# A change to a kernel

A Trainium2 kernel in Tile for eight cores. Each change is traced through the code before it is run; then its result is given, and at the end why.

## The inputs

From the reference program:

~~~python
kernel_name = 'mk_seq_postln_d1_jaxref_r8_02c4b4'
_drawn_inputs = setup_float32
def setup_float32(seed: int=0):
    np.random.seed(seed)
    _w = jnp.asarray
    def _L0_attn_setup():
        import jax, jax.numpy as jnp
        import numpy as np
        DIM = 128
        HEADS = 16
        DIM_HEAD = DIM // HEADS
        LATENT = DIM // 4
        SCALE = DIM_HEAD ** (-0.5)
        key = jax.random.key(0)
        ks = jax.random.split(key, 8)
        B, S = (2, 256)
        init = lambda k, shape, fan_in: jax.random.normal(k, shape, jnp.float32) * fan_in ** (-0.5)
        return {'x': jax.random.normal(ks[0], (B, S, DIM), jnp.float32), 'Wq': init(ks[1], (DIM, DIM), DIM), 'bq': jnp.zeros((DIM,), jnp.float32), 'Wl': init(ks[2], (DIM, LATENT), DIM), 'bl': jnp.zeros((LATENT,), jnp.float32), 'Wk': init(ks[3], (LATENT, DIM), LATENT), 'bk': jnp.zeros((DIM,), jnp.float32), 'Wv': init(ks[4], (LATENT, DIM), LATENT), 'bv': jnp.zeros((DIM,), jnp.float32), 'Wo': init(ks[5], (DIM, DIM), DIM), 'bo': jnp.zeros((DIM,), jnp.float32)}
    _L0_attn_in = _L0_attn_setup()
    def _L0_ffn_setup():
        import jax, jax.numpy as jnp
        import numpy as np
        B, L, H, E, FF, C = (4, 256, 128, 8, 512, 2)
        key = jax.random.key(0)
        ks = jax.random.split(key, 6)
        s = 0.02
        return {'x': jax.random.normal(ks[0], (B, L, H), dtype=jnp.float32), 'Wg': jax.random.normal(ks[1], (H, E), dtype=jnp.float32) * s, 'W1': jax.random.normal(ks[2], (E, H, FF), dtype=jnp.float32) * s, 'b1': jnp.zeros((E, FF), dtype=jnp.float32), 'W2': jax.random.normal(ks[3], (E, FF, H), dtype=jnp.float32) * s, 'b2': jnp.zeros((E, H), dtype=jnp.float32)}
    _L0_ffn_in = _L0_ffn_setup()
    _d = {'L0_attn_x': _L0_attn_in['x'], 'L0_attn_Wq': _L0_attn_in['Wq'], 'L0_attn_bq': _L0_attn_in['bq'], 'L0_attn_Wl': _L0_attn_in['Wl'], 'L0_attn_bl': _L0_attn_in['bl'], 'L0_attn_Wk': _L0_attn_in['Wk'], 'L0_attn_bk': _L0_attn_in['bk'], 'L0_attn_Wv': _L0_attn_in['Wv'], 'L0_attn_bv': _L0_attn_in['bv'], 'L0_attn_Wo': _L0_attn_in['Wo'], 'L0_attn_bo': _L0_attn_in['bo'], 'L0_ffn_Wg': _L0_ffn_in['Wg'], 'L0_ffn_W1': _L0_ffn_in['W1'], 'L0_ffn_b1': _L0_ffn_in['b1'], 'L0_ffn_W2': _L0_ffn_in['W2'], 'L0_ffn_b2': _L0_ffn_in['b2']}
    _x0 = _d['L0_attn_x']
    _d['L0_attn_x'] = jax.random.normal(jax.random.fold_in(jax.random.key(0), 1), (16, 256, 128), dtype=_x0.dtype)
    del _x0
    return _d
def setup_float32(seed=0):
    import zlib
    import numpy as np
    out = dict(_drawn_inputs(seed))
    spreads = {'L0_attn_bq': (0.0, 0.436),
     'L0_attn_bl': (0.0, 0.1),
     'L0_attn_bk': (0.0, 0.8),
     'L0_attn_bv': (0.0, 0.1),
     'L0_attn_bo': (0.0, 0.1),
     'L0_ffn_b1': (0.0, 0.427),
     'L0_ffn_b2': (0.0, 0.1)}
    factors = {}
    for name, (base, spread) in spreads.items():
        noise = np.random.default_rng([zlib.crc32(name.encode()), seed]).standard_normal(out[name].shape)
        drawn = base * np.exp(spread * noise) if base else spread * noise
        out[name] = jnp.asarray(drawn.astype(out[name].dtype))
    for name, factor in factors.items():
        out[name] = (out[name] * factor).astype(out[name].dtype)
    return out
def setup_inputs():
    return {k: jnp.asarray(v).astype(jnp.bfloat16) for k, v in setup_float32(0).items()}
~~~

## The kernel

This version passes the check below.

~~~python
import numpy as np
import ml_dtypes
import concourse.bass as bass
from concourse import mybir
from concourse.libnrt import CoreAddress, get_dma_mask_from_physical, logical_to_physical_core_id
BF16 = mybir.dt.bfloat16
FP16 = mybir.dt.float16
F32 = mybir.dt.float32
ALU = mybir.AluOpType
ACTF = mybir.ActivationFunctionType
AX = mybir.AxisListType
ET = mybir.EngineType
DIM = 128
NH = 16
DH = 8
LAT = 32
E = 8
FF = 512
K_SEL = 1024
EPS = 1e-5
SCALE = DH ** -0.5
NCAND = 16
SAFE = 72.0
NITER = 6
GROUPS = [list(range(8))]
def input_shard_spec():
    return {"L0_attn_x": (("core_a", "core_b", "hbm"), None, None)}
def _consts():
    p = np.arange(128)
    ident = np.eye(128, dtype=np.float32)
    heads = (p[:, None] // DH == p[None, :] // DH).astype(np.float32)
    cbf = heads.astype(ml_dtypes.bfloat16)
    cols = []
    c = p % NCAND
    offs = [2.0 * (c + 1) / 17.0 ** (i + 1) for i in range(NITER)] + [np.zeros(128)]
    cols.append(offs[0] - 1.0)
    for i in range(NITER):
        cols.append(offs[i + 1] - offs[i])
    for i in range(NITER):
        cols += [np.full(128, 2.0 / 17.0 ** (i + 1))] * NCAND
    cf = np.stack(cols, axis=1).astype(np.float32)
    cf = np.concatenate([cf, ident], axis=1).astype(np.float32)
    c16 = (p[:, None] % NCAND == np.arange(NCAND)[None, :]).astype(np.float16)
    return cbf, np.ascontiguousarray(cf), c16
def kernel(tc, ins, outs):
    nc = tc.nc
    out = outs[0]
    x_d = ins["L0_attn_x"]
    cbf_np, cf_np, c16_np = _consts()
    cbf_d = nc.inline_tensor(cbf_np, name="k_cbf")
    cf_d = nc.inline_tensor(cf_np, name="k_cf")
    c16_d = nc.inline_tensor(c16_np, name="k_c16")
    NCF = cf_np.shape[1]
    with tc.sbuf_pool(name="w", bufs=1) as wp, tc.sbuf_pool(name="work", bufs=4) as kp, \
            tc.psum_pool(name="small", bufs=1) as smp, tc.manual_schedule(engines={ET.PE, ET.Activation, ET.DVE, ET.Pool, ET.SP}):
        a2a_in = wp.tile([128, 512], F32, name="a2a_in")
        a2a_out = wp.tile([128, 512], F32, name="a2a_out")
        tau_all = wp.tile([128, 8, 1], F32, name="tau_all")
        o_mine = [wp.tile([128, 2, 128], BF16, name=f"o_mine{b}") for b in range(2)]
        o_all = [wp.tile([128, 8, 256], BF16, name=f"o_all{b}") for b in range(2)]
        with tc.collective(replica_groups=GROUPS, shared_outs=[a2a_out[:], tau_all[:], o_all[0][:], o_all[1][:]],
                           sems=5) as cc:
            s_tau, s_a2a, s_out = cc.sems[0], cc.sems[1:3], cc.sems[3:5]
            x_sb = wp.tile([128, 4, 128], BF16, name="x_sb")
            identt = wp.tile([128, 128], BF16, name="identt")
            ident = identt[:]
            heads = wp.tile([128, 128], BF16, name="heads")
            hm = wp.tile([128, NH], F32, name="hm")
            vmask = wp.tile([128, 4], F32, name="vmask")
            wl = wp.tile([128, 128], BF16, name="wl")
            wq = wp.tile([128, 128], BF16, name="wq")
            wk = wp.tile([128, 128], BF16, name="wk")
            wv = wp.tile([128, 128], BF16, name="wv")
            bl = wp.tile([128, 1], BF16, name="bl")
            bq = wp.tile([128, 1], BF16, name="bq")
            bo = wp.tile([128, 128], BF16, name="bo")
            wo = wp.tile([128, 128], BF16, name="wo")
            cf = wp.tile([128, NCF], F32, name="cf")
            m16 = wp.tile([128, NCAND], FP16, name="m16")
            wg = wp.tile([128, E], BF16, name="wg")
            wg0 = wp.tile([128, E], BF16, name="wg0")
            w1 = wp.tile([128, E, FF], BF16, name="w1")
            w10 = wp.tile([128, E, FF], BF16, name="w10")
            w2 = wp.tile([128, E, 4, 128], BF16, name="w2")
            b2z = wp.tile([128, 4, 128], BF16, name="b2z")
            dum = wp.tile([1, 8], F32, name="dum")
            onesb = wp.tile([128, 128], BF16, name="onesb")
            km = wp.tile([128, 2, 4, 256], BF16, name="km")
            nc.gpsimd.memset(identt[:], 0.0)
            nc.gpsimd.affine_select(out=identt[:], in_=identt[:], pattern=[[-1, 128]], compare_op=ALU.not_equal,
                                    fill=1.0, base=0, channel_multiplier=1)
            nc.vector.memset(onesb[:], 1.0)
            nc.vector.memset(dum[:], 0.0)
            nc.vector.memset(wl[:, LAT:128], 0.0)
            nc.vector.memset(bl[:], 0.0)
            nc.vector.memset(bl[LAT:LAT + 1, :], 1.0)
            nc.vector.memset(wk[:], 0.0)
            nc.vector.memset(wv[:], 0.0)
            nc.vector.memset(hm[:], 1.0)
            nc.vector.memset(km[:, 0], 0.0)
            def xload(eng, b):
                eng.dma_start(out=x_sb[:, 2 * b:2 * b + 2, :], in_=x_d[b].rearrange("(p i) d -> p i d", i=2))
            xload(nc.sync, 0)
            nc.scalar.dma_start(out=wl[:, 0:LAT], in_=ins["L0_attn_Wl"][:, :])
            nc.sync.dma_start(out=wq[:], in_=ins["L0_attn_Wq"][:, :])
            nc.scalar.dma_start(out=bl[0:LAT, :], in_=ins["L0_attn_bl"][:].unsqueeze(1))
            nc.sync.dma_start(out=wk[0:LAT, :], in_=ins["L0_attn_Wk"][:, :])
            nc.sync.dma_start(out=bq[:], in_=ins["L0_attn_bq"][:].unsqueeze(1))
            nc.gpsimd.dma_start(out=wk[LAT:LAT + 1, :], in_=ins["L0_attn_bk"][:].unsqueeze(0))
            xload(nc.sync, 1)
            nc.gpsimd.affine_select(out=hm[:], in_=hm[:], pattern=[[-DH, NH]], compare_op=ALU.is_ge,
                                    fill=0.0, base=0, channel_multiplier=1)
            nc.gpsimd.affine_select(out=hm[:], in_=hm[:], pattern=[[DH, NH]], compare_op=ALU.is_ge,
                                    fill=0.0, base=DH - 1, channel_multiplier=-1)
            nc.gpsimd.dma_start(out=wv[0:LAT, :], in_=ins["L0_attn_Wv"][:, :])
            nc.gpsimd.dma_start(out=wv[LAT:LAT + 1, :], in_=ins["L0_attn_bv"][:].unsqueeze(0))
            C0 = 0
            C1 = C0 + 1 + NITER
            C2 = C1 + NITER * NCAND
            identf = cf[:, C2:C2 + 128]
            nc.scalar.activation(dum[:], dum[:], ACTF.Exp)
            gbh = wp.tile([128, 128], BF16, name="gbh")
            gb = wp.tile([128, 4, E], F32, name="gb")
            mhalf = wp.tile([128, 4], F32, name="mhalf")
            half = wp.tile([128, 1], F32, name="half")
            latT = wp.tile([128, 512], BF16, name="latT")
            vaug = wp.tile([128, 4, NH, DH + 1], BF16, name="vaug")
            ht = wp.tile([128, 4, 128], BF16, name="ht")
            nc.vector.memset(vaug[:, :, :, DH:DH + 1], 1.0)
            nc.vector.memset(ht[:, :, 0:1], 1.0)
            nc.vector.memset(bo[:], 0.0)
            nc.vector.memset(gbh[:], 0.0)
            nc.gpsimd.memset(mhalf[:], -0.5)
            nc.gpsimd.memset(half[:], 0.5)
            nc.gpsimd.memset(km[:, 1], 0.0)
            nc.gpsimd.memset(b2z[:], 0.0)
            nc.gpsimd.memset(w10[0:1, :, :], 0.0)
            nc.sync.dma_start(out=wo[:], in_=ins["L0_attn_Wo"][:, :])
            nc.sync.dma_start(out=bo[0:1, :], in_=ins["L0_attn_bo"][:].unsqueeze(0))
            nc.sync.dma_start(out=cf[:], in_=cf_d[:, :])
            nc.sync.dma_start(out=heads[:], in_=cbf_d[:, :])
            nc.sync.dma_start(out=m16[:], in_=c16_d[:, :])
            nc.sync.dma_start(out=wg[:], in_=ins["L0_ffn_Wg"][:, :])
            nc.sync.dma_start(out=wg0[:], in_=ins["L0_ffn_Wg"][0:1, :].broadcast_to([128, E]))
            W1 = ins["L0_ffn_W1"]
            nc.sync.dma_start(out=w1[0:1, :, :], in_=ins["L0_ffn_b1"][:, :].unsqueeze(0))
            for g in range(2):
                es = slice(4 * g, 4 * g + 4)
                nc.sync.dma_start(out=w1[1:128, es, :], in_=W1[es, 1:128, :].rearrange("e h f -> h e f"))
                nc.sync.dma_start(out=w10[1:128, es, :],
                                  in_=W1[es, 0:1, :].rearrange("e h f -> h e f").broadcast_to([127, 4, FF]))
            for g in range(2):
                es = slice(4 * g, 4 * g + 4)
                nc.sync.dma_start(out=w2[:, es], in_=ins["L0_ffn_W2"][es].rearrange("e (c p) h -> p e c h", p=128))
            for t in range(4):
                nc.sync.dma_start(out=b2z[8 * t:8 * t + 8, t, :], in_=ins["L0_ffn_b2"][:, :])
            xT = wp.tile([128, 512], BF16, name="xT")
            qT = wp.tile([128, 512], BF16, name="qT")
            qm = wp.tile([128, 2, 4, 256], BF16, name="qm")
            hT = wp.tile([128, 4, 128], BF16, name="hT")
            def tok(b):
                return slice(b * 256, (b + 1) * 256)
            pools = {}
            def ps_pool(tag):
                return pools.get(tag, smp)
            def warm(n, tag):
                w_ps = ps_pool(tag).tile([128, 128], F32, name="w_ps", tag=tag)
                for _ in range(n):
                    nc.tensor.matmul(w_ps[:], lhsT=onesb[:], rhs=onesb[:], start=True, stop=True)
            def proj_x(b, tag):
                t_ps = smp.tile([128, 256], BF16, name="t_ps", tag=tag)
                for i in range(2):
                    nc.tensor.transpose(t_ps[:, i * 128:(i + 1) * 128], x_sb[:, 2 * b + i, :], ident)
                nc.vector.tensor_copy(xT[:, tok(b)], t_ps[:])
            def proj_lat(b, tag):
                lat_ps = smp.tile([128, 256], F32, name="lat_ps", tag=tag)
                nc.tensor.matmul(lat_ps[:], lhsT=wl[:], rhs=xT[:, tok(b)], start=True, stop=True)
                nc.vector.tensor_scalar(latT[:, tok(b)], lat_ps[:], bl[:], None, op0=ALU.add)
            def mul_q(b, dst):
                nc.tensor.matmul(dst, lhsT=wq[:], rhs=xT[:, tok(b)], start=True, stop=True)
            def proj_q(b, dst, eng):
                if eng is nc.scalar:
                    nc.scalar.activation(qT[:, tok(b)], dst, ACTF.Identity, bias=bq[:])
                else:
                    nc.vector.tensor_scalar(qT[:, tok(b)], dst, bq[:], None, op0=ALU.add)
            def proj_k(b, dst):
                nc.tensor.matmul(dst, lhsT=wk[:], rhs=latT[:, tok(b)], start=True, stop=True)
            def rows_k(b, src, r, eng):
                rows = slice(32 * r, 32 * r + 32)
                if eng is nc.scalar:
                    nc.scalar.copy(km[rows, b, r, :], src[rows, :])
                else:
                    nc.vector.tensor_copy(km[rows, b, r, :], src[rows, :])
            def mask_q(b, v):
                nc.vector.tensor_scalar(qm[:, b, v, :], qT[:, tok(b)], vmask[:, v:v + 1], None, op0=ALU.mult)
            def proj_v(b, tag):
                v_ps = smp.tile([128, 2, 128], F32, name="v_ps", tag=tag)
                for i in range(2):
                    t = 2 * b + i
                    nc.tensor.matmul(v_ps[:, i, :], lhsT=latT[:, t * 128:(t + 1) * 128], rhs=wv[:],
                                     start=True, stop=True)
                nc.vector.tensor_copy(vaug[:, 2 * b:2 * b + 2, :, 0:DH],
                                      v_ps[:].rearrange("p t (h d) -> p t h d", h=NH))
            UNITS = [(b, jb, rp, vp) for b in range(2) for rp in range(2) for vp in range(2) for jb in range(2)]
            s_tiles, p_tiles, pvs = {}, {}, {}
            def scores(g):
                b, jb, rp, vp = UNITS[g]
                s_ps = (tp if g % 3 == 2 else up).tile([128, 2, 2, 256], F32, name="s_ps", tag="t" if g % 3 == 2 else "u")
                s_tiles[g] = s_ps
                for ri in range(2):
                    nc.tensor.matmul(s_ps[:, ri], lhsT=km[:, b, 2 * rp + ri, jb * 128:(jb + 1) * 128],
                                     rhs=qm[:, b, 2 * vp:2 * vp + 2, :], start=True, stop=True)
            def expo(g):
                pt = kp.tile([128, 2, 2, 256], BF16, name="pt")
                p_tiles[g] = pt
                nc.scalar.activation(pt[:], s_tiles.pop(g)[:], ACTF.Exp, scale=SCALE)
            def pvmul(g):
                b, jb, rp, vp = UNITS[g]
                blk = 2 * b + jb
                first = g % 8 == 0
                if first:
                    pvs[b] = smp.tile([128, 2, NH, DH + 1], F32, name="pv", tag="B" if b == 0 else "A")
                pv, pt = pvs[b], p_tiles.pop(g)
                for ri in range(2):
                    for vi in range(2):
                        h = 4 * (2 * rp + ri) + 2 * vp + vi
                        for ib in range(2):
                            nc.tensor.matmul(pv[:, ib, h, :], lhsT=pt[:, ri, vi, ib * 128:(ib + 1) * 128],
                                             rhs=vaug[:, blk, h, :], start=first, stop=(jb == 1),
                                             skip_group_check=True)
                            first = False
            ats, ys, mvs, rss, bnd_ps = {}, {}, {}, {}, {}
            at_all = wp.tile([128, 2, 2, 128], BF16, name="at_all")
            def att_norm(b, rp, n=1):
                pv, H2 = pvs[b], n * NH // 2
                hs = slice(rp * NH // 2, rp * NH // 2 + H2)
                rec = kp.tile([128, 2, H2], F32, name="rec")
                nc.vector.reciprocal(rec[:], pv[:, :, hs, DH])
                nc.vector.tensor_tensor(at_all[:, b].rearrange("p i (h d) -> p i h d", h=NH)[:, :, hs, :],
                                        pv[:, :, hs, 0:DH],
                                        rec[:].unsqueeze(3).broadcast_to([128, 2, H2, DH]), op=ALU.mult)
            def att_res(b, tag):
                yx = ps_pool(tag).tile([128, 272], F32, name="y_ps", tag=tag)
                bnd_ps[b] = yx
                y_ps = yx[:, 0:256].rearrange("p (i d) -> p i d", i=2)
                ys[b] = y_ps
                for i in range(2):
                    nc.tensor.matmul(y_ps[:, i, :], lhsT=ident, rhs=x_sb[:, 2 * b + i, :], start=(i == 0), stop=False,
                                     skip_group_check=True)
                    nc.tensor.matmul(y_ps[:, i, :], lhsT=onesb[:], rhs=bo[:], start=False, stop=False,
                                     skip_group_check=True)
            def att_T(b, tag):
                aT_ps = ps_pool(tag).tile([128, 2, 128], BF16, name="aT_ps", tag=tag)
                for i in range(2):
                    nc.tensor.transpose(aT_ps[:, i, :], at_all[:, b, i, :], ident)
                aT = kp.tile([128, 2, 128], BF16, name="aT")
                nc.vector.tensor_copy(aT[:], aT_ps[:])
                ats[b] = aT
            def att_out(b):
                aT = ats.pop(b)
                for i in range(2):
                    nc.tensor.matmul(ys[b][:, i, :], lhsT=aT[:, i, :], rhs=wo[:], start=False, stop=True,
                                     skip_group_check=True)
            def ln_stats(src, key):
                n = len(src)
                st = kp.tile([128, n, 6], F32, name="st")
                mv = kp.tile([128, n, 2], F32, name="mv")
                for i in range(n):
                    nc.vector.bn_stats(st[:, i, :], src[i])
                for i in range(n):
                    nc.vector.bn_aggr(mv[:, i, :], st[:, i, :])
                ve = kp.tile([128, n], F32, name="ve")
                nc.vector.tensor_scalar(ve[:], mv[:, :, 1], EPS, None, op0=ALU.add)
                rs = kp.tile([128, n], F32, name="rs")
                nc.gpsimd.tensor_tensor(rs[:], ve[:], mhalf[:, 0:n], op=ALU.pow)
                mvs[key], rss[key] = mv, rs
            def att_ln(b):
                ln_stats([ys[b][:, i, :] for i in range(2)], b)
            def att_ht(b):
                for i in range(2):
                    nc.vector.tensor_scalar(ht[:, 2 * b + i, 1:128], ys[b][:, i, 1:128], mvs[b][:, i, 0:1],
                                            rss[b][:, i:i + 1], op0=ALU.subtract, op1=ALU.mult)
            h0 = wp.tile([128, 4], BF16, name="h0")
            def att_h0(b):
                for i in range(2):
                    nc.vector.tensor_scalar(h0[:, 2 * b + i:2 * b + i + 1], ys[b][:, i, 0:1], mvs[b][:, i, 0:1],
                                            rss[b][:, i:i + 1], op0=ALU.subtract, op1=ALU.mult)
            def put_h0(b):
                nc.gpsimd.tensor_copy(ht[:, 2 * b:2 * b + 2, 0], h0[:, 2 * b:2 * b + 2])
            def ht_T(b, tag):
                hT_ps = ps_pool(tag).tile([128, 2, 128], BF16, name="hT_ps", tag=tag)
                for i in range(2):
                    nc.tensor.transpose(hT_ps[:, i, :], ht[:, 2 * b + i, :], ident)
                nc.vector.tensor_copy(hT[:, 2 * b:2 * b + 2, :], hT_ps[:])
            hTf = hT[:].rearrange("p t k -> p (t k)")
            def logits(b, tag):
                l_ps = ps_pool(tag).tile([128, 256], F32, name="l_ps", tag=tag)
                nc.tensor.matmul(l_ps[:], lhsT=wgr[:].rearrange("p e c -> p (e c)"), rhs=hTf[:, tok(b)],
                                 start=True, stop=True)
                nc.vector.tensor_copy(a2a_in[:, tok(b)], l_ps[:])
            lt = wp.tile([128, 4, E], F32, name="lt")
            lts = {}
            def logits_T(b):
                if b == 0:
                    lts[0] = smp.tile([128, 4, E], F32, name="lt_ps", tag="B")
                for t in (2 * b, 2 * b + 1):
                    nc.tensor.matmul(lts[0][:, t, :], lhsT=hT[:, t, :], rhs=wgp[:], start=True, stop=True)
                if b == 1:
                    nc.vector.tensor_copy(lt[:], lts[0][:])
            wgp = wp.tile([128, E], BF16, name="wgp")
            wgr = wp.tile([128, E, NCAND], BF16, name="wgr")
            w1p = wp.tile([128, E, FF], BF16, name="w1p")
            sq = wp.tile([128, E], BF16, name="sq")
            bnd2 = wp.tile([128, 1], F32, name="bnd2")
            bnd = wp.tile([128, 1], F32, name="bnd")
            off = wp.tile([128, 1 + NITER], F32, name="off")
            stp = wp.tile([128, NITER, NCAND + 1], F32, name="stp")
            def prep_gate():
                nc.vector.tensor_sub(wgp[:], wg[:], wg0[:])
                nc.vector.tensor_copy(wgr[:], wgp[:].unsqueeze(2).broadcast_to([128, E, NCAND]))
                nc.vector.tensor_mul(sq[:], wg[:], wg[:])
            def prep_norm():
                nrm = bnd_ps[0][:, 264:264 + E]
                nc.tensor.matmul(nrm, lhsT=onesb[:], rhs=sq[:], start=False, stop=True, skip_group_check=True)
                nc.vector.tensor_reduce(bnd2[:], nrm, axis=AX.X, op=ALU.max)
                nc.vector.tensor_scalar(bnd2[:], bnd2[:], 128.0 * 1.05, 1e-12, op0=ALU.mult, op1=ALU.add)
                nc.gpsimd.tensor_tensor(bnd[:], bnd2[:], half[:], op=ALU.pow)
            def prep_steps():
                nc.vector.tensor_scalar(off[:], cf[:, C0:C1], bnd[:], None, op0=ALU.mult)
                nc.vector.tensor_scalar(stp[:, :, 0:NCAND], cf[:, C1:C2].rearrange("p (i c) -> p i c", c=NCAND),
                                        bnd[:], None, op0=ALU.mult)
            def prep_w1(e):
                nc.gpsimd.tensor_sub(w1p[:, e, :], w1[:, e, :], w10[:, e, :])
            FU = [(b, e) for b in range(2) for e in range(E)]
            u_tiles, h_tiles, y2s = {}, {}, {}
            ysb = wp.tile([128, E, 4, 128], BF16, name="ysb")
            def ffn1(f, half_):
                b, e = FU[f]
                if half_ == 0 and f not in u_tiles:
                    u_tiles[f] = up.tile([128, 4, 256], F32, name="u_ps", tag="u")
                for c in (2 * half_, 2 * half_ + 1):
                    nc.tensor.matmul(u_tiles[f][:, c, :], lhsT=w1p[:, e, c * 128:(c + 1) * 128], rhs=hTf[:, tok(b)],
                                     start=True, stop=True)
            def gelu(f):
                hid = kp.tile([128, 4, 256], BF16, name="hid")
                h_tiles[f] = hid
                nc.scalar.activation(hid[:], u_tiles.pop(f)[:], ACTF.Gelu)
            def ffn2(f, i):
                b, e = FU[f]
                if i == 0:
                    y2s[f] = yp.tile([128, 2, 128], F32, name="y2", tag="y2")
                hid = h_tiles[f]
                for c in range(4):
                    nc.tensor.matmul(y2s[f][:, i, :], lhsT=hid[:, c, i * 128:(i + 1) * 128], rhs=w2[:, e, c, :],
                                     start=(c == 0), stop=(c == 3))
            def ffn_ev(f):
                b, e = FU[f]
                y2 = y2s.pop(f)
                if f in GATED and f not in EV_ACT:
                    for i in range(2):
                        nc.vector.tensor_scalar(ysb[:, e, 2 * b + i, :], y2[:, i, :], gb[:, 2 * b + i, e:e + 1],
                                                None, op0=ALU.mult)
                elif f in GATED:
                    for i in range(2):
                        nc.scalar.activation(ysb[:, e, 2 * b + i, :], y2[:, i, :], ACTF.Copy,
                                             scale=gb[:, 2 * b + i, e:e + 1])
                elif f in EV_ACT:
                    nc.scalar.copy(ysb[:, e, 2 * b:2 * b + 2, :], y2[:])
                else:
                    nc.vector.tensor_copy(ysb[:, e, 2 * b:2 * b + 2, :], y2[:])
            cmp = wp.tile([128, 512], FP16, name="cmp")
            srch = {"cand": off[:, 0:1]}
            def send_logits(b):
                inc = cc.remote_dma_broadcast_einops(a2a_out[:, tok(b)], a2a_in[:, tok(b)], remote_sem=s_a2a[b],
                                                     rearrange="R (S c) f -> S (R c) f")
                cc.wait_inc(s_a2a[b], inc, acquire=[a2a_out[:, tok(b)]])
            def search_init():
                n_ps = smp.tile([128, NCAND + 1], F32, name="n_ps", tag="A")
                nc.vector.memset(n_ps[:, NCAND:NCAND + 1], 1e9)
                srch["n"] = n_ps
            def search_first(b):
                if b == 0:
                    srch["cnt2"] = kp.tile([128, 2], FP16, name="cnt2")
                with nc.allow_low_precision(reason="counts up to 512 are exact in fp16"):
                    nc.vector.tensor_scalar(cmp[:, tok(b)], a2a_out[:, tok(b)], srch["cand"], 0.0, op0=ALU.is_ge,
                                            op1=ALU.add, accum_out=srch["cnt2"][:, b:b + 1])
                if b == 0:
                    nc.vector.tensor_add(stp[:, 0, NCAND:NCAND + 1], srch["cand"], off[:, 1:2])
            def search_count(it):
                cnt = kp.tile([128, 1], FP16, name="cnt")
                with nc.allow_low_precision(reason="counts up to 512 are exact in fp16"):
                    nc.vector.tensor_scalar(cmp[:], a2a_out[:], srch["cand"], 0.0, op0=ALU.is_ge, op1=ALU.add,
                                            accum_out=cnt[:])
                srch["cnt"] = cnt
                nc.vector.tensor_add(stp[:, it, NCAND:NCAND + 1], srch["cand"], off[:, it + 1:it + 2])
            def search_sum(it):
                parts = [srch["cnt2"][:, 0:1], srch["cnt2"][:, 1:2]] if it == 0 else [srch["cnt"][:]]
                for k, c in enumerate(parts):
                    nc.tensor.matmul(srch["n"][:, 0:NCAND], lhsT=c.broadcast_to([128, 128]), rhs=m16[:],
                                     start=(k == 0), stop=(k == len(parts) - 1))
            def search_update(it):
                ge = kp.tile([128, NCAND + 1], F32, name="ge")
                cand = kp.tile([128, 1], F32, name="cand")
                nc.vector.scalar_tensor_tensor(ge[:], srch["n"][:], float(K_SEL) - 0.5, stp[:, it, :],
                                               op0=ALU.is_ge, op1=ALU.mult, accum_out=cand[:])
                srch["cand"] = cand[:]
            def search_send():
                inc = cc.remote_dma_broadcast_einops(tau_all[:], srch["cand"], remote_sem=s_tau,
                                                     repeat="R p f -> S p R f")
                cc.wait_inc(s_tau, inc, acquire=[tau_all[:]])
            sg = wp.tile([128, 4, E], F32, name="sg")
            gT = wp.tile([128, 128], BF16, name="gT")
            zs = {}
            def gate_sig():
                nc.scalar.activation(sg[:], lt[:], ACTF.Tanh, scale=0.5)
                nc.vector.tensor_scalar(sg[:], sg[:], 0.5, 0.5, op0=ALU.mult, op1=ALU.add)
            def gates():
                gm = wp.tile([128, 4, E], F32, name="gm")
                nc.vector.tensor_tensor(gm[:], lt[:], tau_all[:].rearrange("p r f -> p (r f)").unsqueeze(1).broadcast_to([128, 4, E]), op=ALU.is_ge)
                nc.vector.tensor_tensor(gb[:], gm[:], sg[:], op=ALU.mult)
                nc.gpsimd.tensor_copy(gbh[:, 0:32].rearrange("p (t e) -> p t e", e=E), gb[:])
            def gates_T():
                gT_ps = smp.tile([128, 128], BF16, name="gT_ps", tag="A")
                nc.tensor.transpose(gT_ps[:], gbh[:], ident)
                nc.vector.tensor_copy(gT[:], gT_ps[:])
            dgs = {}
            def diag(t, e, eng):
                dg = dgp.tile([128, 128], BF16, name="dg", tag=f"dg{t}_{e}")
                dgs[t, e] = dg
                if eng == "v":
                    nc.vector.tensor_scalar(dg[:], ident, gb[:, t, e:e + 1], None, op0=ALU.mult)
                elif eng == "p":
                    nc.gpsimd.tensor_scalar(dg[:], ident, gb[:, t, e:e + 1], 1.0, op0=ALU.mult, op1=ALU.mult)
                else:
                    nc.scalar.activation(dg[:], ident, ACTF.Copy, scale=gb[:, t, e:e + 1])
            def comb_start(b, i, tag):
                if tag == "u":
                    zs[b, i] = up.tile([128, 4, 256], F32, name="z_ps", tag="u")[:, 0, 0:128]
                    first = True
                else:
                    if tag not in zs:
                        zs[tag] = smp.tile([128, 2, 128], F32, name="z_ps", tag=tag)
                        first = True
                    else:
                        first = False
                    zs[b, i] = zs[tag][:, i, :]
                nc.tensor.matmul(zs[b, i], lhsT=ident, rhs=ht[:, 2 * b + i, :], start=first, stop=False,
                                 skip_group_check=True)
            def comb_bias(b, i):
                nc.tensor.matmul(zs[b, i], lhsT=gT[:], rhs=b2z[:, 2 * b + i, :], start=False, stop=False,
                                 skip_group_check=True)
            def comb(b, i, e, last):
                t = 2 * b + i
                lhsT = ident if 8 * b + e in GATED else dgs[t, e][:]
                nc.tensor.matmul(zs[b, i], lhsT=lhsT, rhs=ysb[:, e, t, :], start=False, stop=last,
                                 skip_group_check=True)
            def final_act():
                nm = kp.tile([128, 2], F32, name="nm")
                nc.vector.tensor_scalar(nm[:], mvs["z0"][:, :, 0], -1.0, None, op0=ALU.mult)
                nb = kp.tile([128, 2], F32, name="nb")
                nc.gpsimd.tensor_tensor(nb[:], nm[:], rss["z0"][:], op=ALU.mult)
                for i in range(2):
                    nc.scalar.activation(o_mine[0][:, i, :], zs[0, i], ACTF.Identity, scale=rss["z0"][:, i:i + 1],
                                         bias=nb[:, i:i + 1])
            def final(i):
                nc.vector.tensor_scalar(o_mine[1][:, i, :], zs[1, i], mvs["z1", i][:, 0, 0:1], rss["z1", i][:],
                                        op0=ALU.subtract, op1=ALU.mult)
            def phys(arm, r):
                return logical_to_physical_core_id(arm.logical - arm.logical % 8 + r, arm.node_id_4)
            def deliver(b):
                ov = out[:, :, :].rearrange("(r b) (p i) d -> b p r (i d)", r=8, b=2, i=2)[b]
                mine = o_mine[b][:].rearrange("p t h -> p (t h)")
                engines = [ET.Pool, ET.SP] if b == 0 else [ET.Pool, ET.SP, ET.Activation]
                for arm in tc.SwitchCoreId(engines, n=512):
                    me = arm.logical % 8
                    if me == 0:
                        inc = sum(get_dma_mask_from_physical(phys(arm, r), phys(arm, 0)).bit_count()
                                  for r in range(1, 8))
                        if b == 0:
                            nc.sync.dma_start(out=ov[:, 0], in_=mine)
                            cc.wait_inc(s_out[b], inc, acquire=[o_all[b][:]])
                            nc.sync.dma_start(out=ov[:, 1:8], in_=o_all[b][:, 1:8])
                        else:
                            nc.scalar.dma_start(out=ov[:, 0], in_=mine)
                            cc.wait_inc(s_out[b], inc, acquire=[o_all[b][:]])
                            nc.sync.dma_start(out=ov[:, 1:5], in_=o_all[b][:, 1:5])
                            nc.scalar.dma_start(out=ov[:, 5:8], in_=o_all[b][:, 5:8])
                    else:
                        to = CoreAddress.from_physical(phys(arm, 0))
                        cc.remote_dma(o_all[b][:, me, :], mine, remote_sem=s_out[b], pid=to.pnc, routing_id=to.rid,
                                      dma_engine_mask=get_dma_mask_from_physical(phys(arm, me), phys(arm, 0)))
            mk = wp.tile([128, 2], F32, name="mk")
            flag = wp.tile([1, 1], mybir.dt.int32, name="flag")
            def k_max(b, src):
                nc.vector.tensor_reduce(mk[:, b:b + 1], src, axis=AX.X, op=ALU.max, apply_absolute_value=True)
            prod = wp.tile([128, 1], BF16, name="prod")
            overs = wp.tile([128, 1], BF16, name="overs")
            def bound_prod():
                mq = wp.tile([128, 1], F32, name="mq")
                nc.vector.tensor_reduce(mq[:], qT[:], axis=AX.X, op=ALU.max, apply_absolute_value=True)
                nc.vector.scalar_tensor_tensor(prod[:], mk[:, 0:1], mk[:, 1:2], mq[:], op0=ALU.max, op1=ALU.mult)
            def bound_heads():
                hs = bnd_ps[0][:, 256:257]
                nc.tensor.matmul(hs, lhsT=heads[:], rhs=prod[:], start=False, stop=True, skip_group_check=True)
                nc.vector.tensor_scalar(overs[:], hs, SAFE / SCALE, None, op0=ALU.is_gt)
            def bound_flag():
                n_over = bnd_ps[0][0:1, 258:259]
                nc.tensor.matmul(n_over, lhsT=overs[:], rhs=onesb[:, 0:1], start=False, stop=True,
                                 skip_group_check=True)
                nc.vector.tensor_copy(flag[:], n_over)
            def attention_max():
                with tc.For_i(0, 2, 1) as b, tc.For_i(0, 2, 1) as i, tc.For_i(0, 4, 1) as r:
                    s_ps = up.tile([128, 4, 256], F32, name="sx_ps", tag="u")
                    for v in range(4):
                        nc.tensor.matmul(s_ps[:, v, :],
                                         lhsT=qm[:].rearrange("p b v t -> p (b v t)")[
                                             :, bass.ds(b * 1024 + i * 128 + v * 256, 128)],
                                         rhs=km[:].rearrange("p b r t -> p (b r t)")[
                                             :, bass.ds(b * 1024 + r * 256, 256)], start=True, stop=True)
                    nm = xp.tile([128, 4], F32, name="nm")
                    nc.vector.tensor_reduce(nm[:], s_ps[:], axis=AX.X, op=ALU.max)
                    nc.vector.tensor_scalar(nm[:], nm[:], -SCALE, None, op0=ALU.mult)
                    px = xp.tile([128, 4, 256], BF16, name="px")
                    for v in range(4):
                        nc.scalar.activation(px[:, v, :], s_ps[:, v, :], ACTF.Exp, scale=SCALE, bias=nm[:, v:v + 1])
                    t_ps = yp.tile([128, 8, 128], BF16, name="tx_ps", tag="y2")
                    for k in range(8):
                        nc.tensor.transpose(t_ps[:, k, :], px[:, k // 2, (k % 2) * 128:(k % 2 + 1) * 128], ident)
                    pT = xp.tile([128, 8, 128], BF16, name="pT")
                    nc.vector.tensor_copy(pT[:], t_ps[:])
                    o_ps = yp.tile([128, 4, DH + 1], F32, name="ox_ps", tag="y2")
                    D1 = DH + 1
                    for k in range(8):
                        nc.tensor.matmul(o_ps[:, k // 2, :], lhsT=pT[:, k, :],
                                         rhs=vaug[:].rearrange("p t h d -> p (t h d)")[
                                             :, bass.ds(b * (2 * NH * D1) + r * (4 * D1)
                                                        + ((k % 2) * NH + k // 2) * D1, D1)],
                                         start=(k % 2 == 0), stop=(k % 2 == 1))
                    nc.vector.tensor_copy(
                        pvs[1][:].rearrange("p i h d -> p (i h d)")[
                            :, bass.ds(i * (NH * D1) + r * (4 * D1), 4 * D1)].rearrange("p (h d) -> p h d", d=D1),
                        o_ps[:])
                    rx = xp.tile([128, 4], F32, name="rx")
                    nc.vector.reciprocal(rx[:], o_ps[:, :, DH])
                    nc.vector.tensor_tensor(
                        at_all[:].rearrange("p b i f -> p (b i f)")[
                            :, bass.ds(b * 256 + i * 128 + r * 32, 32)].rearrange("p (h d) -> p h d", d=DH),
                        o_ps[:, :, 0:DH], rx[:].unsqueeze(2).broadcast_to([128, 4, DH]), op=ALU.mult)
            with tc.psum_pool(name="up", bufs=2) as up, tc.sbuf_pool(name="dgp", bufs=1) as dgp:
                with tc.psum_pool(name="tp", bufs=1) as tp:
                    warm(16, "B")
                    proj_x(0, "A")
                    q0 = up.tile([128, 256], F32, name="q0", tag="u")
                    k0 = tp.tile([128, 256], F32, name="k0", tag="t")
                    warm(4, "B")
                    proj_lat(0, "A")
                    nc.vector.tensor_reduce(vmask[:], hm[:].rearrange("p (r v) -> p v r", v=4), axis=AX.X, op=ALU.add)
                    mul_q(0, q0[:])
                    proj_q(0, q0[:], nc.scalar)
                    warm(4, "B")
                    proj_k(0, k0[:])
                    rows_k(0, k0, 0, nc.scalar)
                    rows_k(0, k0, 1, nc.scalar)
                    mask_q(0, 0)
                    mask_q(0, 1)
                    warm(7, "B")
                    scores(0)
                    scores(1)
                    rows_k(0, k0, 2, nc.vector)
                    rows_k(0, k0, 3, nc.vector)
                    mask_q(0, 2)
                    mask_q(0, 3)
                    k_max(0, k0[:])
                    proj_v(0, "A")
                    proj_x(1, "B")
                    qk1 = {}
                    def side(g):
                        if g == 0:
                            proj_lat(1, "A")
                        elif g == 1:
                            t = smp.tile([128, 2, 256], F32, name="qk1", tag="A")
                            qk1["k"] = t[:, 1, :]
                            mul_q(1, t[:, 0, :])
                            proj_k(1, t[:, 1, :])
                            proj_q(1, t[:, 0, :], nc.vector)
                            for v in range(2):
                                mask_q(1, v)
                            for r in range(2):
                                rows_k(1, t[:, 1, :], r, nc.vector)
                        elif g == 2:
                            for r in range(2, 4):
                                rows_k(1, qk1["k"], r, nc.vector)
                            k_max(1, qk1["k"])
                            for v in range(2, 4):
                                mask_q(1, v)
                        elif g == 5:
                            proj_v(1, "A")
                            bound_prod()
                            prep_w1(0)
                            prep_w1(1)
                            prep_w1(2)
                        elif g == 6:
                            prep_gate()
                        elif g == 7:
                            att_norm(0, 0, 2)
                        elif g == 8:
                            att_T(0, "B")
                        elif g == 9:
                            att_res(0, "B")
                            att_out(0)
                            bound_heads()
                            att_ln(0)
                        elif g == 10:
                            bound_flag()
                            prep_w1(3)
                        elif g == 11:
                            prep_norm()
                            att_norm(1, 0)
                            att_ht(0)
                            att_h0(0)
                            prep_steps()
                            prep_w1(4)
                    for g in range(15):
                        expo(g)
                        if g + 2 < 16:
                            scores(g + 2)
                        pvmul(g)
                        side(g)
                        if g == 13:
                            over = nc.values_load(flag[:], engines=[ET.PE, ET.Activation, ET.DVE, ET.Pool, ET.SP])
                yp_scope = tc.psum_pool(name="yp", bufs=2, reuse_waits="tile")
                yp = yp_scope.__enter__()
                pools["y2"] = yp
                ht_T(0, "y2")
                expo(15)
                warm(7, "y2")
                pvmul(15)
                ffn1(0, 0)
                ffn1(0, 1)
                with tc.sbuf_pool(name="xp", bufs=2) as xp:
                    with tc.If(over != 0, preferred_fallthrough_block=False):
                        attention_max()
                        att_T(0, "y2")
                        att_res(0, "y2")
                        att_out(0)
                        att_ln(0)
                        att_ht(0)
                        att_h0(0)
                        ht_T(0, "y2")
                        ffn1(0, 0)
                        ffn1(0, 1)
                nc.scalar.activation(dum[:], dum[:], ACTF.Gelu)
                GATED = {12, 13, 14, 15}
                EV_AT = {0: 1.6, 5: 1.45, 9: 1.5, 13: .85}
                EV_ACT = {3, 7, 11, 12, 14, 15}
                ev = []
                def at(t, fn, *a):
                    ev.append((t, len(ev), fn, a))
                T0, TF = 3.4, 1.1
                at(-1, att_norm, 1, 1)
                at(0.8, att_T, 1, "A")
                at(0.85, att_res, 1, "B")
                at(1.5, att_out, 1)
                at(0.9, ffn1, 1, 0)
                at(1.8, ffn1, 1, 1)
                at(1.6, att_ln, 1)
                at(2.1, logits, 0, "A")
                at(3.0, send_logits, 0)
                at(3.3, att_ht, 1)
                at(4.85, ht_T, 1, "A")
                at(5.3, logits, 1, "A")
                at(5.5, send_logits, 1)
                at(5.45, search_first, 0)
                at(3.31, att_h0, 1)
                at(5.45, put_h0, 0)
                at(5.45, put_h0, 1)
                at(5.51, search_init)
                at(2.1, prep_w1, 5)
                at(2.2, prep_w1, 6)
                at(2.3, prep_w1, 7)
                at(9.5, logits_T, 0)
                at(11.3, logits_T, 1)
                at(14.2, gate_sig)
                TS, TI = 7.25, 1.5
                SUM_AT = [.74, .67, .8, .74, .74, .7]
                at(TS, search_first, 1)
                for it in range(NITER):
                    if it:
                        at(TS + TI * it, search_count, it)
                    at(TS + TI * it + SUM_AT[it], search_sum, it)
                    at(TS + TI * it + 1.15, search_update, it)
                TE = TS + TI * NITER
                at(TE, search_send)
                TG = TE + .6
                at(TG, gates)
                for f in range(16):
                    base = T0 + TF * f
                    at(base - 1.0, gelu, f)
                    if f + 2 < 16:
                        at(base, ffn1, f + 2, 0)
                        at(base + .26, ffn1, f + 2, 1)
                    at(base + .53, ffn2, f, 0)
                    at(base + .79, ffn2, f, 1)
                    at(base + (1.4 if f in EV_ACT else EV_AT.get(f, 1.1)), ffn_ev, f)
                def diags(b, e0, e1, engs):
                    k = 0
                    for e in range(e0, e1):
                        if 8 * b + e in GATED:
                            continue
                        for i in range(2):
                            diag(2 * b + i, e, engs[k % len(engs)])
                            k += 1
                at(TG + .3, diags, 0, 0, 3, "vpv")
                at(TG + .35, gates_T)
                at(T0 + TF * 12 + 1.15, diags, 0, 3, 6, "vpv")
                at(T0 + TF * 12 + 1.2, diags, 0, 6, 8, "vpv")
                at(T0 + TF * 13 + 1.2, diags, 1, 0, 4, "vpvpvp")
                TC = T0 + TF * 15 + .5
                at(TG, comb_start, 1, 0, "B")
                for i in range(2):
                    at(TC - .05, comb_start, 0, i, "A")
                for e in range(8):
                    for i in range(2):
                        at(TC, comb, 0, i, e, e == 7)
                for i in range(2):
                    at(TC - .02, comb_bias, 0, i)
                TZ = TC + 1
                at(TC + .5, comb_start, 1, 1, "u")
                at(TZ, ln_stats, [(0, 0), (0, 1)], "z0")
                at(TZ + .01, final_act)
                for i in range(2):
                    for k, e in enumerate([0, 1, 2, 4, 5, 3, 6, 7]):
                        at(TZ + .1 + .5 * i, comb, 1, i, e, k == 7)
                    at(TZ + .05 + .5 * i, comb_bias, 1, i)
                    at(TZ + .2 + .5 * i, ln_stats, [(1, i)], ("z1", i))
                at(TZ + .4, deliver, 0)
                at(TZ + 2.3, final, 0)
                at(TZ + 2.3, final, 1)
                ev.sort(key=lambda q: (q[0], q[1]))
                for _, _, fn, a in ev:
                    if fn is ln_stats:
                        a = ([zs[k] for k in a[0]], a[1])
                    fn(*a)
                deliver(1)
                yp_scope.__exit__(None, None, None)
~~~

## The check

Each version is built for the chip and then run in the instruction-level simulator with its race detector on. The run must end, and the outputs must be finite and agree with the reference within bounds. A version can fail by a data race, a semaphore race, a deadlock, NaN or inf, wrong values, a read of memory that it has not written, or a refusal by the build. The simulator fills memory that was never written with NaN and refuses most reads of bytes that still belong to an earlier tile. Tile gives a tile its slot at its first write; tiles of one tag take their slots in the order in which the code first writes them, while other ready work may be reordered; a deadlock over slots is found when the kernel is built. The race detector takes semaphore waits and drains, with what follows from them, as order. Queue order serves between TensorE's matmuls and transposes, except in the row-tile case below; on another engine it does not order a compute instruction's write after an earlier compute instruction's read, whatever the distance. It also counts as data races, when nothing orders them, two engines on one PSUM bank and 32-partition quadrant, reads included; two matmuls from different row tiles of one tiling mode into one bank and quadrant; and two Pool instructions in which different Q7 cores both read or both write the same 16 partitions, the cores being counted from each operand's start partition. A wait on an engine's compute instruction covers its earlier compute instructions. Most reads of SBUF or PSUM bytes last written under another tensor's name are refused, padding included.

## Change 1, to the kernel above

~~~diff
--- before.py
+++ after.py
@@ -411,8 +411,9 @@
             sg = wp.tile([128, 4, E], F32, name="sg")
             gT = wp.tile([128, 128], BF16, name="gT")
             zs = {}
+            def gate_tanh():
+                nc.scalar.activation(sg[:], lt[:], ACTF.Tanh, scale=0.5)
             def gate_sig():
-                nc.scalar.activation(sg[:], lt[:], ACTF.Tanh, scale=0.5)
                 nc.vector.tensor_scalar(sg[:], sg[:], 0.5, 0.5, op0=ALU.mult, op1=ALU.add)
             def gates():
                 gm = wp.tile([128, 4, E], F32, name="gm")
@@ -650,58 +651,58 @@
                         ffn1(0, 0)
                         ffn1(0, 1)
                 nc.scalar.activation(dum[:], dum[:], ACTF.Gelu)
-                GATED = {12, 13, 14, 15}
-                EV_AT = {0: 1.6, 5: 1.45, 9: 1.5, 13: .85}
+                GATED = {11, 12, 13, 14, 15}
                 EV_ACT = {3, 7, 11, 12, 14, 15}
                 ev = []
                 def at(t, fn, *a):
                     ev.append((t, len(ev), fn, a))
-                T0, TF = 3.4, 1.1
+                def base(f):
+                    return (2.82, 3.87, 5.2)[f] if f < 3 else 6.3 + 1.065 * (f - 3)
                 at(-1, att_norm, 1, 1)
                 at(0.8, att_T, 1, "A")
                 at(0.85, att_res, 1, "B")
+                at(0.9, ffn1, 1, 0)
                 at(1.5, att_out, 1)
-                at(0.9, ffn1, 1, 0)
+                at(1.6, att_ln, 1)
                 at(1.8, ffn1, 1, 1)
-                at(1.6, att_ln, 1)
                 at(2.1, logits, 0, "A")
-                at(3.0, send_logits, 0)
-                at(3.3, att_ht, 1)
-                at(4.85, ht_T, 1, "A")
-                at(5.3, logits, 1, "A")
-                at(5.5, send_logits, 1)
-                at(5.45, search_first, 0)
-                at(3.31, att_h0, 1)
-                at(5.45, put_h0, 0)
-                at(5.45, put_h0, 1)
-                at(5.51, search_init)
                 at(2.1, prep_w1, 5)
                 at(2.2, prep_w1, 6)
                 at(2.3, prep_w1, 7)
-                at(9.5, logits_T, 0)
-                at(11.3, logits_T, 1)
-                at(14.2, gate_sig)
-                TS, TI = 7.25, 1.5
-                SUM_AT = [.74, .67, .8, .74, .74, .7]
-                at(TS, search_first, 1)
+                at(2.5, send_logits, 0)
+                at(3.3, att_ht, 1)
+                at(3.31, att_h0, 1)
+                at(4.95, ht_T, 1, "A")
+                at(5.7, logits, 1, "A")
+                at(5.75, search_first, 0)
+                at(5.76, put_h0, 0)
+                at(5.76, put_h0, 1)
+                at(5.8, send_logits, 1)
+                at(5.81, search_init)
+                COUNT_AT = [7.4, 8.45, 9.6, 10.9, 12.25, 13.55]
+                SUM_AT = [8.1, 9.2, 10.5, 11.7, 13.0, 14.5]
+                UPDATE_AT = [8.3, 9.42, 10.72, 12.05, 13.35, 14.72]
                 for it in range(NITER):
-                    if it:
-                        at(TS + TI * it, search_count, it)
-                    at(TS + TI * it + SUM_AT[it], search_sum, it)
-                    at(TS + TI * it + 1.15, search_update, it)
-                TE = TS + TI * NITER
-                at(TE, search_send)
-                TG = TE + .6
+                    at(COUNT_AT[it], *((search_count, it) if it else (search_first, 1)))
+                    at(SUM_AT[it], search_sum, it)
+                    at(UPDATE_AT[it], search_update, it)
+                at(9.3, logits_T, 0)
+                at(11.75, logits_T, 1)
+                at(13.0, gate_tanh)
+                at(14.8, search_send)
+                at(14.9, gate_sig)
+                TG = 15.6
                 at(TG, gates)
+                EV_AT = {0: 5.55, 1: 5.85, 2: 6.35, 4: 9.15, 5: 10.3, 6: 11.6, 8: 12.95, 9: 14.25, 10: 15.0,
+                         13: base(13) + .85}
                 for f in range(16):
-                    base = T0 + TF * f
-                    at(base - 1.0, gelu, f)
+                    at(base(f) - 1.0, gelu, f)
                     if f + 2 < 16:
-                        at(base, ffn1, f + 2, 0)
-                        at(base + .26, ffn1, f + 2, 1)
-                    at(base + .53, ffn2, f, 0)
-                    at(base + .79, ffn2, f, 1)
-                    at(base + (1.4 if f in EV_ACT else EV_AT.get(f, 1.1)), ffn_ev, f)
+                        at(base(f), ffn1, f + 2, 0)
+                        at(base(f) + .26, ffn1, f + 2, 1)
+                    at(base(f) + .53, ffn2, f, 0)
+                    at(base(f) + .79, ffn2, f, 1)
+                    at(EV_AT.get(f, base(f) + 1.4), ffn_ev, f)
                 def diags(b, e0, e1, engs):
                     k = 0
                     for e in range(e0, e1):
@@ -711,25 +712,23 @@
                             diag(2 * b + i, e, engs[k % len(engs)])
                             k += 1
                 at(TG + .3, diags, 0, 0, 3, "vpv")
-                at(TG + .35, gates_T)
-                at(T0 + TF * 12 + 1.15, diags, 0, 3, 6, "vpv")
-                at(T0 + TF * 12 + 1.2, diags, 0, 6, 8, "vpv")
-                at(T0 + TF * 13 + 1.2, diags, 1, 0, 4, "vpvpvp")
-                TC = T0 + TF * 15 + .5
+                at(TG + .9, gates_T)
+                at(TG + .91, diags, 0, 3, 8, "vpv")
+                at(base(13) + 1.0, diags, 1, 0, 3, "vpvpvp")
                 at(TG, comb_start, 1, 0, "B")
-                for i in range(2):
-                    at(TC - .05, comb_start, 0, i, "A")
+                TC = base(14) + .4
+                for i in range(2):
+                    at(TC, comb_start, 0, i, "A")
+                    at(TC + .01, comb_bias, 0, i)
                 for e in range(8):
                     for i in range(2):
-                        at(TC, comb, 0, i, e, e == 7)
-                for i in range(2):
-                    at(TC - .02, comb_bias, 0, i)
-                TZ = TC + 1
-                at(TC + .5, comb_start, 1, 1, "u")
-                at(TZ, ln_stats, [(0, 0), (0, 1)], "z0")
-                at(TZ + .01, final_act)
-                for i in range(2):
-                    for k, e in enumerate([0, 1, 2, 4, 5, 3, 6, 7]):
+                        at(TC + .02, comb, 0, i, e, e == 7)
+                at(TC + 1, ln_stats, [(0, 0), (0, 1)], "z0")
+                at(TC + 1.01, final_act)
+                TZ = base(15) + 1
+                at(TZ, comb_start, 1, 1, "u")
+                for i in range(2):
+                    for k, e in enumerate([0, 1, 3, 4, 5, 2, 6, 7]):
                         at(TZ + .1 + .5 * i, comb, 1, i, e, k == 7)
                     at(TZ + .05 + .5 * i, comb_bias, 1, i)
                     at(TZ + .2 + .5 * i, ln_stats, [(1, i)], ("z1", i))
~~~

### Trace

1. The diff, hunk by hunk.
 - `gate_sig` is split: `gate_tanh` does the Tanh on ScalarE (`lt` to `sg`) and `gate_sig` keeps the in-place VectorE affine on `sg`.
 - `GATED` gains 11 (b=1, e=3).
 - `EV_AT` is moved and re-filled, with default `base(f) + 1.4`.
 - `T0, TF` become a function `base(f)`.
 - The attention, logits, search and gate times move. They touch tags A and B, semaphores `s_a2a` and `s_tau`, and `srch`.
 - `ffn1`, `ffn2`, `gelu` and `ffn_ev` times move (tags u, y2; tiles `hid`, `ysb`).
 - Diag calls are regrouped: `diags, 0, 3, 8` and `diags, 1, 0, 3`.
 - The tail is rebuilt: `TC = base(14) + .4`, `TZ = base(15) + 1`. The block-1 `comb` order becomes `[0, 1, 3, 4, 5, 2, 6, 7]`.

2. Times of `base`: f0 2.82, f1 3.87, f2 5.2, f3 6.3, f4 7.365, f5 8.43, f6 9.495, f7 10.56, f8 11.625, f9 12.69, f10 13.755, f11 14.82, f12 15.885, f13 16.95, f14 18.015, f15 6.3 + 12·1.065 = 19.08. Events are sorted by time and then by append index, so these numbers give the order in which the code issues accesses. Tile derives its dependencies from that order.

3. Is `sg` written before it is read? `logits_T, 1` at 11.75 copies `lt`; `gate_tanh` at 13.0 reads it; `gate_sig` at 14.9 follows; `gates` at 15.6 reads `sg` and `tau_all`. `search_send` at 14.8 comes after the last update at 14.72. Writer precedes reader in every case.

4. Does the search keep its chain? Round 0: `search_first(0)` 5.75, `search_first(1)` 7.4, sum 8.1, update 8.3. Round 1: 8.45, 9.2, 9.42. Round 3: 10.9, 11.7, 12.05. Round 5: 13.55, 14.5, 14.72. Each count follows the preceding update. `send_logits, 0` at 2.5 follows `logits, 0` at 2.1, and `send_logits, 1` at 5.8 follows `logits, 1` at 5.7. `search_first(0)` follows the first wait and `search_first(1)` the second. `search_init` at 5.81 writes `n_ps` before the first sum. The chain is intact.

5. Could tag A or B hold a tile that is still needed? Tag A: `att_T` 0.8, `logits` 2.1, `ht_T` 4.95, `logits` 5.7, `n_ps` 5.81 with last use 14.72, `gT_ps` 16.5, `z_ps` 18.415. Tag B: `y_ps` 0.85 with last reader `att_h0` 3.31, `lt_ps` 9.3 with its copy at 11.75, `z_ps` 15.6. Each last reader is issued before the next first write. `put_h0` at 5.76 comes after `ht_T` at 4.95, so the transpose still sees the ones column.

6. Tag u, two slots. `ffn1, 2` at 2.82 follows `gelu(0)` at 1.82; `ffn1, 4` at 5.2 follows `gelu(2)` at 4.2; `ffn1, 15` at 16.95 follows `gelu(13)` at 15.95. The tail tile at 20.08 follows `gelu(14)` at 17.015. `ffn1, 8` at 9.495 needs `hT` of block 1, copied at 4.95. No cycle appears.

7. Tag y2, two slots: it is enough that `ffn_ev(f)` is issued before `ffn2(f+2, 0)` and after `ffn2(f, 1)`. f0: 3.61 < 5.55 < 5.73. f1: 4.66 < 5.85 < 6.83. f2: 5.99 < 6.35 < 7.895. f6: 10.285 < 11.6 < 12.155. f9: 13.48 < 14.25 < 15.35. f11: 15.61 < 16.22 < 17.48. f13: 17.74 < 17.8 < 19.61. For f14 and f15 no `ffn2(f+2, 0)` exists. Slots do not deadlock.

8. Is `gb` ready for the newly gated 11? `ffn_ev(11)` at 16.22 follows `gates` at 15.6. Since 11 is in `EV_ACT`, it runs `nc.scalar.activation(... ACTF.Copy, scale=gb[...])`, a PSUM source with a per-partition scale, which ScalarE may take. `comb` then uses `ident` for (1, 3), so the missing diag for e=3 is never looked up. For block 0, `diags` 0..2 at 15.9 and 3..7 at 16.51 precede `comb` at 18.435. Block 1 e=0..2 at 17.95 precede 20.18. All `dgs` keys exist.

9. The block-0 tail. `comb_start` 18.415, `comb_bias` 18.425 after `gates_T` 16.5, `comb` 18.435, `ln_stats` 19.415, `final_act` 19.425. All block-0 `ysb` is written by `ffn_ev(7)` at 11.96, the last of that block. Nothing is missing here.

10. The block-1 tail: does each `comb(1, i, e)` come after its `ffn_ev(8+e)`? `TZ` is 20.08. For i=0 the eight matmuls stand at `TZ + .1 + .5 * i` = 20.18; for i=1 they stand at 20.68. `ffn_ev(14)` is at 18.015 + 1.4 = 19.415, before both. `ffn_ev(15)` has no `EV_AT` entry, so it falls to `base(f) + 1.4` = 20.48. That is later than 20.18.
 The order is therefore `ffn2(15, 1)` 19.87, `comb_start(1, 1)` 20.08, `comb_bias(1, 0)` 20.13, `comb(1, 0, ...)` 20.18, `ln_stats` z1,0 at 20.28, and only then `ffn_ev(15)` at 20.48.

11. What does `comb(1, 0, 7)` read? `rhs=ysb[:, e, t, :]` with e=7, t=2. The only writer of `ysb[:, 7, 2, :]` is `ffn_ev(15)` with b=1, e=7, i=0. `ysb` has no memset, so the matmul is issued before any write of those bytes. Tile sees the later ScalarE write as a write after a read and makes it wait, so the order is fixed, with no race. In the old schedule `ffn_ev(15)` came at 21.3 and `comb` at 21.5, so the data was there.

12. What do those bytes hold? `ysb` is in pool `w` with `bufs=1`, open for the whole kernel, so no earlier tile owns the space. The slot exists because other parts of `ysb` were written. The bytes carry the NaN fill. The matmul with `ident` adds NaN into `zs[1, 0]`, `bn_stats` carries it to `mvs` and `rss`, and `final(0)` writes NaN to `o_mine[1]`. For i=1 at 20.68 the data is ready, and that half is right.

13. Remaining places: `deliver(0)` at 20.48 follows `final_act`, and `final` at 22.38 follows both `ln_stats`. These are in order.

14. Weighing: one fault stands, and it is certain on every schedule. `comb(1, 0, 7)` precedes the sole writer of its `ysb` slice. The bytes are NaN fill belonging to their own tile, so a refusal over another tile's data is not expected; NaN surfacing in PSUM and the output is the likelier report. A never-written-read report would be the same fault under another name.

Verdict before the run: it produces NaN or inf (chance of passing: 3 in 100).

### Result

The version read memory that it had not written, or went out of bounds.

~~~text
concourse.bass_interp.WorkerFailure: Worker process crashed during simulation: 1 (exit code 1), 2 (exit code 1), 3 (exit code 1), 4 (exit code 1), 5 (exit code 1), 6 (exit code 1), 7 (exit code 1), 8 (exit code 1)
Worker 1 raised RuntimeError: Attempt to read data for sbuf tensor ysb_214 (id: 59) accessed memory that's uninitialized
(The other workers' errors are in this exception's `raised`, and on stderr.)
~~~

## Trying a fix

Steps 10 to 12 found this fault, though it came as a refused read, not NaN. `ysb_214` is `ysb`; its unwritten slice is that of `comb(1, 0, 7)` at 20.18, before `ffn_ev(15)` at 20.48. An `EV_AT` entry of 19.93 for 15 keeps the new tail.

~~~diff
--- before.py
+++ after.py
@@ -695,5 +695,5 @@
                 at(TG, gates)
                 EV_AT = {0: 5.55, 1: 5.85, 2: 6.35, 4: 9.15, 5: 10.3, 6: 11.6, 8: 12.95, 9: 14.25, 10: 15.0,
-                         13: base(13) + .85}
+                         13: base(13) + .85, 15: base(15) + .85}
                 for f in range(16):
                     at(base(f) - 1.0, gelu, f)
~~~

`ffn_ev(15)` now stands at 19.93, after `ffn2(15, 1)` at 19.87 and before `comb(1, 0, 7)` at 20.18. Both halves of expert 7 are then written before either block-1 sum reads them. No tile, slot or count changes. On ScalarE the evacuation still follows `final_act` at 19.425 and waits only for TensorE work issued earlier. The remaining risk is a fault later in the tail that the refused read hid; recounting the other evacuations, slots and diagonals shows none. Chance of passing: 92 in 100.

The patched version passed the check.

The pass confirms that the evacuation at 19.93 feeds `comb(1, 0, 7)`, a true dependency; no chip ran it. The patch cures the fault, adds no order beyond what the data needs, and gives up only the default 0.61 between `ffn2(15, 1)` and its evacuation. Raising `TZ` above 20.38 would be another way, since `comb(1, 0, 7)` stands at `TZ + .1` and must come after 20.48. The forecast's "waits only for TensorE work issued earlier" is false: unit 15 is in `GATED`, so ScalarE also reads `gb`, written by VectorE.

## Why change 1 failed

The deciding rule comes from the check: a matmul's read of bytes never written is refused at the read. A read traced before its only writer has no producer to wait for; the later write can only wait for the read.

The kernel before the change was protected by 21.3 for `ffn_ev(15)` against 21.5 for `comb`.

A chip would be harmed too (not run): the matmul would add leftover SBUF bytes in place of expert 7's term for that tile, by the code's order.

The trace in hindsight. The trace's verdict reached the right cause but named the wrong form of failure. Steps 10 and 11 decided it, and both recount correctly.

Step 12 is false in "The matmul with `ident` adds NaN into `zs[1, 0]`": the run stopped with a refusal at that read, so no NaN was reported, and the NaN it goes on to trace through `bn_stats` and `final(0)` into `o_mine[1]` did not arise either. Step 14 preferred "NaN surfacing in PSUM and the output" as the likelier report; the report was the unwritten read. That preference was a guess. Step 1 is false in saying that the attention times move: `att_norm`, `att_T`, `att_res`, `att_out`, `att_ln`, `att_ht` and `att_h0` keep theirs, and only some of their lines change place. Nothing turns on it.

The times in steps 2 to 10 recount. The patched version's pass clears the search, slot and gating doubts of steps 3 to 8 for the simulator, since it differs from the failing version only in the `EV_AT` entry for unit 15.

To carry over. When a change retimes a sorted event list, compare each consumer's time with its own producer's, default entries included: a consumer sorted ahead of its only writer reads unwritten bytes, and this simulator refuses most such reads, a matmul's included.
